# A change to a kernel

A Trainium2 kernel in Tile for eight cores. Each change is traced through the code before it is run; then its result is given, and at the end why.

## The inputs

From the reference program:

~~~python
kernel_name = 'mk_macaron_d1_jaxref_r8_0481f6'
_drawn_inputs = setup_float32
def setup_float32(seed: int=0):
    np.random.seed(seed)
    _w = jnp.asarray
    def _L0_attn_setup():
        import jax, jax.numpy as jnp
        import numpy as np
        key = jax.random.key(0)
        ks = jax.random.split(key, 6)
        B_, S, D, N = (8, 512, 128, 16)
        return {'x': jax.random.normal(ks[0], (B_, S, D), dtype=jnp.float32), 'A': jax.random.normal(ks[1], (N, N), dtype=jnp.float32), 'B': jax.random.normal(ks[2], (D, N), dtype=jnp.float32), 'C': jax.random.normal(ks[3], (N, D), dtype=jnp.float32), 'W_out': jax.random.normal(ks[4], (D, D), dtype=jnp.float32) * 0.02, 'b_out': jax.random.normal(ks[5], (D,), dtype=jnp.float32) * 0.02}
    _L0_attn_in = _L0_attn_setup()
    def _L0_ffn_setup():
        import jax, jax.numpy as jnp
        import numpy as np
        D_IN, D_HID = (128, 512)
        def _ternary(key, shape):
            return jax.random.randint(key, shape, -1, 2).astype(jnp.float32)
        def _tlin(x, w, s):
            return jnp.einsum('bsi,oi->bso', x, w) * s
        key = jax.random.key(0)
        ks = jax.random.split(key, 12)
        inv = lambda fan: 1.0 / np.sqrt(fan).astype(np.float32)
        return {'x': jax.random.normal(ks[0], (4, 256, D_IN), dtype=jnp.float32), 'w1_w': _ternary(ks[1], (D_HID, D_IN)), 'w1_s': jax.random.uniform(ks[2], (D_HID,), dtype=jnp.float32) * inv(D_IN), 'w2_w': _ternary(ks[3], (D_HID, D_IN)), 'w2_s': jax.random.uniform(ks[4], (D_HID,), dtype=jnp.float32) * inv(D_IN), 'h1_w': _ternary(ks[5], (D_HID, D_HID)), 'h1_s': jax.random.uniform(ks[6], (D_HID,), dtype=jnp.float32) * inv(D_HID), 'h2_w': _ternary(ks[7], (D_HID, D_HID)), 'h2_s': jax.random.uniform(ks[8], (D_HID,), dtype=jnp.float32) * inv(D_HID), 'w3_w': _ternary(ks[9], (D_IN, D_HID)), 'w3_s': jax.random.uniform(ks[10], (D_IN,), dtype=jnp.float32) * inv(D_HID)}
    _L0_ffn_in = _L0_ffn_setup()
    _d = {'L0_attn_x': _L0_attn_in['x'], 'L0_attn_A': _L0_attn_in['A'], 'L0_attn_B': _L0_attn_in['B'], 'L0_attn_C': _L0_attn_in['C'], 'L0_attn_W_out': _L0_attn_in['W_out'], 'L0_attn_b_out': _L0_attn_in['b_out'], 'L0_ffn_w1_w': _L0_ffn_in['w1_w'], 'L0_ffn_w1_s': _L0_ffn_in['w1_s'], 'L0_ffn_w2_w': _L0_ffn_in['w2_w'], 'L0_ffn_w2_s': _L0_ffn_in['w2_s'], 'L0_ffn_h1_w': _L0_ffn_in['h1_w'], 'L0_ffn_h1_s': _L0_ffn_in['h1_s'], 'L0_ffn_h2_w': _L0_ffn_in['h2_w'], 'L0_ffn_h2_s': _L0_ffn_in['h2_s'], 'L0_ffn_w3_w': _L0_ffn_in['w3_w'], 'L0_ffn_w3_s': _L0_ffn_in['w3_s']}
    _x0 = _d['L0_attn_x']
    _d['L0_attn_x'] = jax.random.normal(jax.random.fold_in(jax.random.key(0), 1), (8, 512, 128), dtype=_x0.dtype)
    del _x0
    return _d
def setup_float32(seed=0):
    import zlib
    import numpy as np
    out = dict(_drawn_inputs(seed))
    spreads = {}
    factors = {}
    for name, (base, spread) in spreads.items():
        noise = np.random.default_rng([zlib.crc32(name.encode()), seed]).standard_normal(out[name].shape)
        drawn = base * np.exp(spread * noise) if base else spread * noise
        out[name] = jnp.asarray(drawn.astype(out[name].dtype))
    for name, factor in factors.items():
        out[name] = (out[name] * factor).astype(out[name].dtype)
    return out
def setup_inputs():
    return {k: jnp.asarray(v).astype(jnp.bfloat16) for k, v in setup_float32(0).items()}
~~~

## The kernel

This version passes the check below.

~~~python
import concourse.bass as bass
from concourse import mybir
F32 = mybir.dt.float32
BF = mybir.dt.bfloat16
ACT = mybir.ActivationFunctionType
ALU = mybir.AluOpType
D = 128
S = 512
N = 16
L = 32
K = S // L
TR = 4
NT = L // TR
TT = K * TR
EPS = 1e-5
SPLIT = (0, 27)
RAW = 1
BIAS = 32
class Op:
    def __init__(self, eng, dur, fn, deps=(), prio=0.0, rel=0.0, alloc=None, frees=(), scan=False):
        self.eng, self.dur, self.fn, self.deps = eng, dur, fn, [d for d in deps if d is not None]
        self.prio, self.rel, self.alloc, self.frees, self.scan = prio, rel, alloc, frees, scan
        self.start = None
class Bank:
    def __init__(self, cls):
        self.cls, self.idx, self.users = cls, None, 0
WAIT = {"pe": 0.02, "act": 0.10, "dve": 0.12, "pool": 0.10}
LONG = {"pe": 0.02, "act": 0.12, "dve": 0.4, "pool": 0.6}
SLACK = {"pe": 0.005, "act": 0.03}
LAT = {"pe": 0.20, "act": 0.175, "dve": 0.145, "pool": 0.08}
def place(ops, banks, fill=None, fill_from=0.0):
    free = {e: 0.0 for e in LAT}
    spare_banks, quota = banks
    pool = [(0.0, b) for b in spare_banks]
    used = dict.fromkeys(quota, 0)
    for o in ops:
        o.left = sum(1 for d in o.deps if d.start is None)
        o.kids = []
        for bk in o.frees:
            bk.users += 1
    for o in ops:
        for d in o.deps:
            d.kids.append(o)
    ready = [o for o in ops if o.left == 0]
    done, held = [], []
    def at(o):
        t = o.rel
        for d in o.deps:
            lat = 0.0 if (d.eng == o.eng == "pe") else LAT[d.eng]
            t = max(t, d.start + d.dur + lat)
        return t
    for o in ready:
        o.at = at(o)
    while ready:
        guard = {}
        for o in ready:
            if o.scan:
                t = max(o.at, free[o.eng])
                guard[o.eng] = min(guard.get(o.eng, 1e9), t)
                if o.eng == "pe":
                    guard["act"] = min(guard.get("act", 1e9), t + o.dur + LAT["pe"])
                else:
                    guard["pe"] = min(guard.get("pe", 1e9), t + o.dur + LAT["act"])
        cand = []
        for o in ready:
            t = max(o.at, free[o.eng])
            if o.alloc is not None:
                if not pool or used[o.alloc.cls] >= quota[o.alloc.cls]:
                    continue
                t = max(t, min(pool)[0])
            g = guard.get(o.eng)
            if not o.scan and g is not None and t < g + 0.064 and t + o.dur > g + SLACK[o.eng]:
                t = g + (0.064 if o.eng == "act" else 0.012)
            cand.append((t, o.prio, o))
        t, _, o = min(cand, key=lambda c: c[:2])
        mine = [c for c in cand if c[2].eng == o.eng]
        t, p, o = min((c for c in mine if c[0] <= t + WAIT[o.eng] or c[1] < 48 and c[0] <= t + LONG[o.eng]),
                      key=lambda c: (c[1], c[0]))
        gap = [c for c in mine if c[0] + c[2].dur <= t + 0.02 and c[2] is not o]
        if gap:
            t, p, o = min(gap, key=lambda c: (c[1], c[0]))
        o.start = t
        free[o.eng] = t + o.dur
        if o.alloc is not None:
            m = min(pool)
            pool.remove(m)
            used[o.alloc.cls] += 1
            o.alloc.idx = m[1]
            o.alloc.begin = t
            held.append(o.alloc)
        for bk in o.frees:
            bk.users -= 1
            bk.end = max(getattr(bk, "end", 0.0), t + o.dur + LAT[o.eng])
            if bk.users == 0:
                pool.append((bk.end, bk.idx))
                used[bk.cls] -= 1
        ready.remove(o)
        done.append(o)
        for k in o.kids:
            k.left -= 1
            if k.left == 0:
                k.at = at(k)
                ready.append(k)
    assert len(done) == len(ops)
    pe = sorted((o for o in done if o.eng == "pe"), key=lambda o: o.start)
    extra = []
    for a, b in zip(pe, pe[1:]):
        t = a.start + a.dur
        while fill is not None and a.start > fill_from and b.start - t > 0.30:
            busy = {bk.idx for bk in held if bk.begin <= t + 0.01 and t < bk.end}
            spare = [i for i in spare_banks if i not in busy]
            back, ahead = (sum(max(0.0, min(o.start + o.dur, w + 3.4) - max(o.start, w)) for o in pe + extra)
                           for w in (t - 3.4, t))
            if spare and min(back, ahead) < 2.0:
                o = Op("pe", 0.23, lambda i=spare[0]: fill(i))
                o.start = t + 0.001
                extra.append(o)
            t += 0.40
    return sorted(done + extra, key=lambda o: o.start)
def input_shard_spec():
    return {"L0_attn_x": (("core_a", "core_b", "hbm"), None, None)}
def kernel(tc, ins, outs):
    nc = tc.nc
    x = ins["L0_attn_x"]
    out = outs[0]
    with tc.sbuf_pool(name="const", bufs=1) as cp, \
         tc.tile_pool(name="dr", bufs=1, space=bass.MemoryType.DRAM) as dp, \
         tc.psum_pool(name="ps", bufs=1) as pp:
        xs = cp.tile([128, NT // 2, D], BF, name="xs")
        xr = x[0].rearrange("(k m j) d -> k m j d", k=K, m=NT // 2)
        def load_x(m, eng):
            eng.dma_start(out=xs[:, m, :], in_=xr[:, m])
        def raw_T(name, c):
            w = ins[name]
            t = cp.tile([128, c, w.shape[0]], BF, name=name + "_t")
            nc.sync.dma_start_transpose(out=t[:] if c > 1 else t[:, 0, :], in_=w[:, :])
            return t
        def raw(name, eng):
            t = cp.tile([128, 4, 128], BF, name=name + "_r")
            eng.dma_start(out=t[:], in_=ins[name][:, :].rearrange("(p b) i -> p b i", b=4))
            return t
        def col(name, eng):
            t = cp.tile([128, 4], BF, name=name + "_c")
            eng.dma_start(out=t[:], in_=ins[name][:].rearrange("(p b) -> p b", b=4))
            return t
        def row(name, eng):
            s = ins[name]
            t = cp.tile([1, s.shape[0]], BF, name=name + "_r")
            eng.dma_start(out=t[:], in_=s[:].rearrange("(o d) -> o d", o=1))
            return t
        ones = cp.tile([128, 128], BF, name="ones")
        ident = cp.tile([128, 128], BF, name="ident")
        mhalf = cp.tile([128, 8], F32, name="mhalf")
        warm = cp.tile([128, 1], F32, name="warm")
        wrm = cp.tile([128, 512], BF, name="wrm")
        An = cp.tile([128, 128], BF, name="An")
        Cn = cp.tile([128, D], BF, name="Cn")
        Wo = cp.tile([D, D], BF, name="Wo")
        Cp = cp.tile([128, D], BF, name="Cp")
        BT = cp.tile([128, 128], BF, name="BT")
        hsA = cp.tile([128, NT, 2, K, TR], BF, name="hsA")
        hw = cp.tile([128, NT, K, TR], BF, name="hw")
        ne = cp.tile([128, K - 1], BF, name="ne")
        st0 = cp.tile([128, K + 1], BF, name="st0")
        st1 = cp.tile([128, K + 1], BF, name="st1")
        xnzA = cp.tile([128, NT, D], BF, name="xnzA")
        xnz = [xnzA[:, g, :] for g in range(NT)]
        stA = cp.tile([128, 20, 9], F32, name="stA")
        hqA = cp.tile([128, 2 * NT, 5, TT], BF, name="hqA")
        ET = mybir.EngineType
        with tc.manual_schedule(engines={ET.DVE, ET.Activation, ET.Pool, ET.SP}):
            load_x(0, nc.sync)
            w1s = col("L0_ffn_w1_s", nc.scalar)
            w2s = col("L0_ffn_w2_s", nc.gpsimd)
            w1n = raw("L0_ffn_w1_w", nc.sync)
            w2n = raw("L0_ffn_w2_w", nc.gpsimd)
            load_x(1, nc.sync)
            h1n = raw_T("L0_ffn_h1_w", 4)
            nc.vector.memset(ones[:], 1.0)
            nc.vector.memset(wrm[:], 1.0)
            nc.vector.memset(mhalf[:], -0.5)
            nc.scalar.activation(warm[:], mhalf[:, 0:1], ACT.Gelu)
            nc.gpsimd.affine_select(out=ident[:], in_=ones[:], pattern=[[-1, 128]], base=0, channel_multiplier=1,
                                    compare_op=ALU.is_equal, fill=0.0)
            h1s = row("L0_ffn_h1_s", nc.gpsimd)
            h2s = row("L0_ffn_h2_s", nc.gpsimd)
            w3s = row("L0_ffn_w3_s", nc.gpsimd)
            for t in [An, BT, stA]:
                nc.vector.memset(t[:], 0.0)
            nc.vector.memset(stA[:, :, 8:9], D * EPS)
            h2n = raw_T("L0_ffn_h2_w", 4)
            w3n = raw_T("L0_ffn_w3_w", 4)
            load_x(2, nc.sync)
            nc.sync.dma_start(out=BT[:, 0:N], in_=ins["L0_attn_B"][:, :])
            nc.sync.dma_start(out=An[0:N, 0:N], in_=ins["L0_attn_A"][:, :])
            load_x(3, nc.sync)
            for t in [Cn, Cp, hw, st0, st1, ne, xnzA]:
                nc.vector.memset(t[:], 0.0)
            nc.sync.dma_start(out=Cn[0:N, :], in_=ins["L0_attn_C"][:, :])
            nc.sync.dma_start(out=Wo[:], in_=ins["L0_attn_W_out"][:, :])
            nc.sync.dma_start(out=Cp[BIAS:BIAS + 1, :], in_=ins["L0_attn_b_out"][:].rearrange("(o d) -> o d", o=1))
        bank = [pp.tile([128, 512], F32, name=f"bank{i}") for i in range(8)]
        for i in range(27):
            nc.tensor.matmul(bank[7][:, 0:128], lhsT=ones[:], rhs=ones[:], start=True, stop=True)
        perm = ident[:].rearrange("p (k h r) -> p h k r", k=K, h=2)
        permc = cp.tile([128, 2, K, TR], BF, name="permc")
        AT = cp.tile([128, 128], BF, name="AT")
        CT = cp.tile([D, 128], BF, name="CT")
        WoT = cp.tile([D, D], BF, name="WoT")
        x1 = cp.tile([128, NT // 2, D], BF, name="x1")
        xnT = cp.tile([D, NT, TT], BF, name="xnT")
        xT1 = cp.tile([D, NT // 2, 2, K, TR], BF, name="xT1")
        xT2 = cp.tile([D, NT, TT], BF, name="xT2")
        x2 = cp.tile([128, NT // 2, D], F32, name="x2")
        WT = {n: cp.tile([128, c, b, 128], BF, name=n + "T")
              for n, c, b in (("w1", 1, 4), ("w2", 1, 4), ("h1", 4, 4), ("h2", 4, 4), ("w3", 4, 1))}
        ops = []
        T0 = 8.8
        RL = {"x0": 11.1, "w1": 12.0, "w1s": 11.45, "w2s": 11.4, "w2": 12.4, "x1": 12.55, "h1": 14.55, "h1s": 13.5,
              "h2": 16.6, "h2s": 14.55, "w3": 17.35, "w3s": 14.55, "A": 19.4, "x2": 18.25, "x3": 19.6}
        def op(eng, dur, fn, deps=(), prio=0.0, rel=0.0, **kw):
            o = Op(eng, dur, fn, deps, prio, max(0.0, rel - T0), **kw)
            ops.append(o)
            return o
        def v(bk, *shape):
            t = bank[bk.idx]
            n = 1
            for d_ in shape:
                n *= d_
            ap = t[:, 0:n]
            if len(shape) == 2:
                return ap.rearrange("p (a b) -> p a b", a=shape[0])
            if len(shape) == 3:
                return ap.rearrange("p (a b c) -> p a b c", a=shape[0], b=shape[1])
            return ap
        MM = 0.033
        idr = 10.8
        def prep(n, raw, sb, c, eng, rel, prio, deps=()):
            e = nc.vector if eng == "dve" else nc.gpsimd
            return op(eng, 0.335 if eng == "dve" else 1.107,
                      lambda: e.tensor_tensor(WT[n][:, c].rearrange("p b q -> p (b q)"), raw[:, c, :], sb[:], ALU.mult),
                      deps, prio, rel)
        def spread(r, rel, prio, cls):
            n = r.shape[1]
            bk = Bank(cls)
            return bk, op("pe", 0.27 * n / 512, lambda: nc.tensor.matmul(v(bk, n), lhsT=ones[0:1, :], rhs=r[:], start=True,
                                                                         stop=True), [], prio, rel, alloc=bk)
        def spread_s(name, r, rel, prio, scale=1.0):
            n = r.shape[1]
            t = cp.tile([128, n], BF, name=name + "_b")
            bk, o = spread(r, rel, prio, "zt")
            o = op("act", 0.05 + n / 1200, lambda: nc.scalar.activation(t[:], v(bk, n), ACT.Copy, scale=scale), [o], prio,
                   frees=[bk])
            return t, o
        def column(name, r, rel, prio):
            bk = Bank("zt")
            t = cp.tile([128, 4], F32, name=name + "_cf")
            def turn():
                for b in range(4):
                    nc.tensor.matmul(v(bk, 4)[:, b:b + 1], lhsT=r[:, b * 128:b * 128 + 128], rhs=ones[0:1, 0:1], start=True,
                                     stop=True)
            o = op("pe", 0.1, turn, [], prio, rel, alloc=bk)
            return t, op("dve", 0.071, lambda: nc.vector.tensor_copy(out=t[:], in_=v(bk, 4)), [o], prio, frees=[bk])
        def prep_T(n, w, c, rel, srel, prio, scale):
            bk = Bank("ab")
            dg = cp.tile([128, 4, 128], BF, name=n + "_dg")
            def diagonals(b0, b1):
                nc.vector.tensor_tensor(
                    dg[:, b0:b1, :], ident[:].rearrange("p (o q) -> p o q", o=1).to_broadcast([128, b1 - b0, 128]),
                    c[:, b0:b1].rearrange("p (b o) -> p b o", o=1).to_broadcast([128, b1 - b0, 128]), ALU.mult)
            def turn():
                for b in range(4):
                    nc.tensor.matmul(v(bk, 4, 128)[:, b, :], lhsT=w[:, b, :], rhs=dg[:, b, :], start=True, stop=True)
            o = op("dve", 0.602, lambda: diagonals(0, 4), [], prio, max(srel, idr))
            o = op("pe", 0.27, turn, [o], prio, rel, alloc=bk)
            wv = WT[n][:, 0].rearrange("i b q -> i (b q)").rearrange("i (p b) -> i b p", b=4)
            if n == "w1":
                return [op("act", 0.477, lambda: nc.scalar.copy(out=wv, in_=v(bk, 4, 128)), [o], prio, frees=[bk])]
            return [op("act", 0.264, lambda: nc.scalar.activation(wv[:, 0:2], v(bk, 4, 128)[:, 0:2], ACT.Copy, scale=scale), [o],
                       prio, frees=[bk]),
                    op("dve", 0.335, lambda: nc.vector.tensor_scalar(wv[:, 2:4], v(bk, 4, 128)[:, 2:4], scale, None, ALU.mult),
                       [o], prio, frees=[bk])]
        ohs = op("pool", 1.0, lambda: nc.gpsimd.tensor_copy(
            out=hsA[:].rearrange("p g h k r -> p (g h k r)"), in_=ident[:, BIAS:BIAS + 1].to_broadcast([128, NT * 2 * TT])),
            [], 70, 26.0)
        hqp = hqA[:].rearrange("p (i h) b t -> p h i b t", h=2)
        ohq = [op("pool", 0.6, lambda h=h: nc.gpsimd.memset(hqp[:, h, :, 4 * (1 - h), :], 0.0), [], 12, 12.2) for h in range(2)]
        lns = []
        def stats(src, sl, deps, prio, name, rel=0.0):
            i = len(lns)
            lns.append(name)
            mv = cp.tile([128, 2], F32, name="mv_" + name)
            rs = cp.tile([128, 1], F32, name="rs_" + name)
            o = op("dve", 0.2, lambda: nc.vector.bn_stats(out=stA[sl, i, 0:6], in_=src()), deps, prio, rel)
            o = op("dve", 0.078, lambda: nc.vector.bn_aggr(out=mv[sl, :], in_=stA[sl, i, :]), [o], prio)
            o = op("pool", 0.505, lambda: nc.gpsimd.tensor_tensor(rs[sl, :], mv[sl, 1:2], mhalf[sl, 0:1], ALU.pow), [o],
                   prio)
            return mv, rs, o
        def ln_pair(m, prio, rel):
            mv, rs, o = stats(lambda: xs[:, m, :], slice(0, 128), [], prio, f"p{m}", rel)
            xn = cp.tile([128, D], BF, name=f"xnp{m}")
            bk = Bank("zt")
            o = op("dve", 0.223, lambda: nc.vector.tensor_scalar(xn[:], xs[:, m, :], mv[:, 0:1], rs[:], ALU.subtract,
                                                                 ALU.mult), [o], prio)
            o = op("pe", 0.066, lambda: nc.tensor.matmul(v(bk, 2, K, TR), lhsT=xn[:], rhs=perm, start=True, stop=True),
                   [o], prio, idr, alloc=bk)
            return op("act", 0.158, lambda: nc.scalar.copy(out=xT1[:, m], in_=v(bk, 2, K, TR)), [o], prio, frees=[bk])
        def rows(gs):
            return slice((gs[0] % 2) * TT, (gs[-1] % 2) * TT + TT)
        def lnT(src, gs, dst, deps, prio, name, frees=(), psum=True):
            sl, n = rows(gs), len(gs)
            xn = xnz[gs[0]] if n == 1 else cp.tile([128, D], BF, name="xn_" + name)
            mv, rs, o = stats(src, sl, deps, prio, name)
            bk = Bank("zt")
            no = op("dve", 0.319 if psum else 0.256,
                    lambda: nc.vector.tensor_scalar(xn[sl, :], src(), mv[sl, 0:1], rs[sl, :], ALU.subtract, ALU.mult),
                    [o], prio, frees=frees)
            o = op("pe", n * MM, lambda: nc.tensor.matmul(v(bk, n * TT), lhsT=xn[:, :], rhs=ident[:, sl], start=True,
                                                          stop=True), [no], prio, alloc=bk)
            o = op("act", 0.05 + n * 0.054, lambda: nc.scalar.copy(out=dst, in_=v(bk, n * TT)), [o], prio, frees=[bk])
            return no, o
        def hidden(wname, wdeps, h, hdeps, dst, n, prio, raw=None):
            bk = Bank("h")
            mm = []
            for c in range(4):
                for b in range(4):
                    w = WT[wname][:, c, b, :] if raw is None else raw[0][:, c, b * 128:b * 128 + 128]
                    mm.append(op("pe", n * MM, lambda b=b, c=c, w=w: nc.tensor.matmul(
                        v(bk, 4, n * TT)[:, b, :], lhsT=w, rhs=h[:, c, :], start=(b == c == 0),
                        stop=(c == 3), skip_group_check=True),
                        [hdeps[c]] + ([wdeps[c]] if raw is None else []) + mm[-1:], prio,
                        rel=0.0 if raw is None else raw[1], alloc=None if mm else bk))
            res = []
            if raw is not None:
                return [op("act", 0.198, lambda b=b: nc.scalar.activation(
                    dst[:, b, :], v(bk, 4, n * TT)[:, b, :], ACT.Gelu, scale=raw[2][:, b:b + 1]),
                    mm + [raw[3]], prio, frees=[bk]) for b in range(4)]
            k = 2 * n
            for q in range(k):
                w = 4 // k
                res.append(op("act", 0.158, lambda q=q, w=w: nc.scalar.activation(
                    dst[:, q * w:q * w + w, :], v(bk, 4, n * TT)[:, q * w:q * w + w, :], ACT.Gelu),
                    mm, prio, frees=[bk]))
            return [res[c * k // 4] for c in range(4)]
        order = {}
        def ffn(gs, i, xT, xdep, pr, res=None):
            n = len(gs)
            w = n * TT
            prio = pr[0]
            if n == 1:
                ab = [Bank("ab")] * 2
                va = lambda: v(ab[0], 2, 4, w)[:, 0]
                vb = lambda: v(ab[0], 2, 4, w)[:, 1]
            else:
                ab = [Bank("ab"), Bank("ab")]
                va = lambda: v(ab[0], 4, w)
                vb = lambda: v(ab[1], 4, w)
            mms = []
            if "last" in order:
                xdep = [xdep, order["last"]]
            else:
                xdep = [xdep]
            for j, vv in ((0, va), (1, vb)):
                mm = []
                for b in range(4):
                    first = not mm and (j == 0 or n == 2)
                    mm.append(op("pe", n * MM, lambda j=j, b=b, vv=vv: nc.tensor.matmul(
                        vv()[:, b, :], lhsT=WT["w1" if j == 0 else "w2"][:, 0, b, :], rhs=xT, start=True, stop=True),
                        xdep + (wd1, wd2)[j] + (mm[-1:] or (mms[0][-1:] if mms else [])), prio,
                        alloc=ab[j] if first else None))
                mms.append(mm)
            order["last"] = mms[1][-1]
            th = cp.tile([128, 4, w], F32, name=f"th{i}")
            u = cp.tile([128, 4, w], F32, name=f"u{i}")
            h = cp.tile([128, 4, w], BF, name=f"h{i}")
            hg = cp.tile([128, 4, w], BF, name=f"hg{i}")
            k = 2 // n
            ths = [op("act", 0.158, lambda q=q: nc.scalar.activation(
                th[:, q * k:q * k + k, :], va()[:, q * k:q * k + k, :], ACT.Tanh, scale=0.5),
                mms[0] + (mms[1] if n == 1 else []), prio) for q in range(2 * n)]
            parts = 2 if i in SPLIT else 1
            uo, ho = [], []
            for q in range(parts):
                bl = slice(q * 4 // parts, (q + 1) * 4 // parts)
                uo.append(op("dve", 0.068 + 0.267 * n / parts, lambda bl=bl: nc.vector.scalar_tensor_tensor(
                    u[:, bl], th[:, bl], 1.0, va()[:, bl], ALU.add, ALU.mult), ths if parts == 1 else [ths[q]], prio,
                    frees=[ab[0]]))
            for q in range(parts):
                bl = slice(q * 4 // parts, (q + 1) * 4 // parts)
                ho.append(op("dve", 0.068 + 0.267 * n / parts, lambda bl=bl: nc.vector.tensor_tensor(
                    h[:, bl], u[:, bl], vb()[:, bl], ALU.mult), [uo[q]] + mms[1], prio, frees=[ab[1]]))
            prio = pr[1]
            o = hidden("h1", wdh1, h, [ho[c * parts // 4] for c in range(4)], hg[:], n, prio, (h1n, RL["h1"], scs[0], osc[0]) if i < RAW else None)
            prio = pr[2]
            if n == 1:
                t = hqA[:, gs[0] + (0 if res is not None else NT)]
                hp = gs[0] % 2
                dst = t[:, hp:hp + 4, :]
                lhs = lambda c: t[:, c:c + 2, :].rearrange("p a b -> p (a b)")
            else:
                hq = cp.tile([128, 4, w], BF, name=f"hq{i}")
                dst = hq[:]
                lhs = lambda c: hq[:, c, :]
            o = hidden("h2", wdh2, hg, o, dst, n, prio, (h2n, RL["h2"], scs[1], osc[1]) if i < RAW else None)
            prio = pr[3]
            z = Bank("zt")
            last = None
            if res is not None:
                o = o + [ohq[gs[0] % 2]]
                last = op("pe", 0.066, lambda: nc.tensor.matmul(v(z, D), lhsT=permc[:].rearrange("p h k r -> p (h k r)"),
                                                                rhs=xs[:, res, :], start=True, stop=False),
                          [o[0], operm], prio, alloc=z)
            for c in range(4):
                last = op("pe", 0.066, lambda c=c: nc.tensor.matmul(
                    v(z, D), lhsT=lhs(c), rhs=WT["w3"][:, c, 0, :],
                    start=(c == 0 and res is None), stop=(c == 3)),
                    [o[c], wd3] + o[4:] + ([last] if last else []), prio, alloc=None if last else z)
            return z, last
        wd1 = prep_T("w1", w1n, w1s, RL["w1"], RL["w1s"], 2, 1.0)
        lnp = {0: ln_pair(0, 4, RL["x0"])}
        wd2 = prep_T("w2", w2n, w2s, RL["w2"], RL["w2s"], 5, 0.5)
        scs, osc = zip(column("h1", h1s, RL["h1s"], 12), column("h2", h2s, RL["h2s"], 12))
        operm = op("dve", 0.102, lambda: nc.vector.tensor_copy(out=permc[:], in_=perm), [], 60, idr)
        h1b, o = spread_s("h1", h1s, RL["h1s"], 19)
        wdh1 = [prep("h1", h1n, h1b, c, "pool" if c > 1 else "dve", RL["h1"], 20, [o]) for c in range(4)]
        h2b, o = spread_s("h2", h2s, RL["h2s"], 29)
        wdh2 = [prep("h2", h2n, h2b, c, "pool" if c > 1 else "dve", RL["h2"], 30, [o]) for c in range(4)]
        w3b, o = spread_s("w3", w3s, RL["w3s"], 10, 0.5)
        wd3 = op("dve", 0.335, lambda: nc.vector.tensor_tensor(
            WT["w3"][:, :, 0, :], w3n[:], w3b[:].rearrange("p (o d) -> p o d", o=1).to_broadcast([128, 4, 128]), ALU.mult),
            [o], 10, RL["w3"])
        groups1 = [(g,) for g in range(NT)]
        groups2 = [(g,) for g in range(NT)]
        for m in range(1, NT // 2):
            lnp[m] = ln_pair(m, (0, 14, 20, 51)[m], RL[f"x{m}"])
        bA = Bank("zt")
        oA = op("pe", 0.066, lambda: nc.tensor.matmul(v(bA, 128), lhsT=An[:], rhs=ident[:], start=True, stop=True), [], 90,
                RL["A"], alloc=bA)
        oA = op("dve", 0.198, lambda: nc.vector.tensor_copy(out=AT[:], in_=v(bA, 128)), [oA], 90, frees=[bA])
        nt_done, x1_done = {}, {}
        for gi, gs in enumerate(groups1):
            m = gs[0] // 2
            sl = rows(gs)
            h0 = gs[0] % 2
            p1 = 19 if gi == 1 else 100 + 10 * gi
            z, o = ffn(gs, gi, xT1[:, m, h0:h0 + len(gs)].rearrange("d h k r -> d (h k r)"), lnp[m],
                       ((6, 7, 8, 9), (16, 17, 18, 19))[gi] if gi < 2 else [p1] * 4, m)
            dst = xnT[:, gs[0]:gs[0] + len(gs), :].rearrange("d g t -> d (g t)")
            n, o = lnT(lambda z=z, sl=sl: v(z, D)[sl, :], gs, dst, [o], (9, 19)[gi] if gi < 2 else p1, f"a{gi}", [z])
            x1o = op("act", 0.158, lambda z=z, sl=sl, m=m: nc.scalar.copy(out=x1[sl, m, :], in_=v(z, D)[sl, :]),
                     [n], 120 if gi < 2 else p1, frees=[z])
            for g in gs:
                nt_done[g], x1_done[g] = o, x1o
        bC, bW, bP = Bank("zt"), Bank("zt"), Bank("zt")
        oC = op("pe", 0.066, lambda: nc.tensor.matmul(v(bC, 128), lhsT=Cn[:], rhs=ident[:], start=True, stop=True), [], 190,
                34.0, alloc=bC)
        oC = op("dve", 0.198, lambda: nc.vector.tensor_copy(out=CT[:], in_=v(bC, 128)), [oC], 190, frees=[bC])
        oW = op("pe", 0.066, lambda: nc.tensor.matmul(v(bW, 128), lhsT=Wo[:], rhs=ident[:], start=True, stop=True), [], 190,
                34.5, alloc=bW)
        oW = op("dve", 0.198, lambda: nc.vector.tensor_copy(out=WoT[:], in_=v(bW, 128)), [oW], 190, frees=[bW])
        oP = op("pe", 0.066, lambda: nc.tensor.matmul(v(bP, 128), lhsT=CT[:], rhs=WoT[:], start=True, stop=True), [oC, oW],
                190, 35.0, alloc=bP)
        oP = op("dve", 0.198, lambda: nc.vector.tensor_copy(out=Cp[0:N, :], in_=v(bP, 128)[0:N, :]), [oP], 190, frees=[bP])
        def sbank(q):
            return bank[6 + q % 2][:, 0:TT].rearrange("p (k r) -> p k r", k=K)
        seq = [(0, g) for g in range(NT)] + [(1, g) for g in range(NT)]
        prev, pdep = st0[:, 0:K], oA
        ends, hs_done, hs_near = [], {}, {}
        for q, (final, g) in enumerate(seq):
            if q == NT:
                prev = st1[:, 0:K]
            ox = op("pe", MM, lambda q=q, g=g: nc.tensor.matmul(
                sbank(q), lhsT=BT[:], rhs=xnT[:, g, :], start=True, stop=False, skip_group_check=True),
                [nt_done[g]] + ([ends[q - 2]] if q >= 2 else []), 1 + 0.01 * q, 17.4)
            for r in range(TR):
                pdep = op("pe", 0.008, lambda q=q, r=r, prev=prev: nc.tensor.matmul(
                    sbank(q)[:, :, r], lhsT=AT[:], rhs=prev, start=False, stop=True, skip_group_check=True),
                    [ox, pdep, ohs if final else None], 0, scan=True)
                gi = [i_ for i_, gs in enumerate(groups2) if g in gs][0]
                buf = hsA[:, gi, g % 2, :, r] if final else hw[:, g, :, r]
                dst = st1[0:N, 1:K + 1] if q == NT - 1 and r == TR - 1 else buf[0:N]
                pdep = op("act", 0.064, lambda q=q, r=r, dst=dst: nc.scalar.activation(
                    dst, sbank(q)[0:N, :, r], ACT.Tanh), [pdep], 0, scan=True)
                prev = buf
                if r == TR - 2:
                    hs_near[g] = pdep
            ends.append(pdep)
            hs_done[g] = pdep
            if q == NT:
                second = pdep
        NG = len(groups2)
        ybufs = [dp.tile([8, len(gs), TT, D], BF, name=f"ybuf{i}") for i, gs in enumerate(groups2)]
        ys = [cp.tile([128, D], BF, name=f"y{i}") for i in range(NG)]
        ov = out[:, :, :].rearrange("b (k c q) d -> c (b k) (q d)", k=K, c=NT)
        fl = cp.tile([N, 1], F32, name="fl")
        fls = cp.tile([N, 8, 1], F32, name="fls")
        redo = cp.tile([1, 1], mybir.dt.int32, name="redo")
        ends2 = hsA[0:N, NT - 1, (NT - 1) % 2, 0:K - 1, TR - 1]
        ccs = []
        def send(i, gs):
            yv = ybufs[i][:].rearrange("s h t d -> s (h t) d")
            inc = ccs[0].remote_dma_broadcast_einops(yv, ys[i][rows(gs), :], remote_sem=ccs[0].sems[i], repeat="R p d -> S R p d")
            ccs[0].wait_inc(ccs[0].sems[i], inc, acquire=[ybufs[i][:]])
            for j, g in enumerate(gs):
                nc.sync.dma_start(out=ov[g], in_=ybufs[i][:, j].rearrange("b (k q) d -> b k (q d)", q=TR))
        for i, gs in enumerate(groups2):
            m = gs[0] // 2
            sl = rows(gs)
            pr = 300 + 10 * i
            ba = Bank("zt")
            o = op("pe", 0.066, lambda m=m, ba=ba: nc.tensor.matmul(
                v(ba, D), lhsT=ident[:], rhs=x1[:, m, :], start=True, stop=False),
                [x1_done[2 * m], x1_done[2 * m + 1], oP, hs_near[gs[-1]]],
                pr, 19.0, alloc=ba)
            o = op("pe", 0.066, lambda i=i, ba=ba: nc.tensor.matmul(
                v(ba, D), lhsT=hsA[:, i].rearrange("p h k r -> p (h k r)"), rhs=Cp[:], start=False, stop=True),
                [o, hs_done[gs[-1]]], pr)
            dst = xT2[:, gs[0]:gs[0] + len(gs), :].rearrange("d g t -> d (g t)")
            n, o = lnT(lambda ba=ba, sl=sl: v(ba, D)[sl, :], gs, dst, [o] + [nt_done[g] for g in gs], pr, f"b{i}", [ba])
            ox2 = op("act", 0.158, lambda ba=ba, sl=sl, m=m: nc.scalar.copy(out=x2[sl, m, :], in_=v(ba, D)[sl, :]),
                     [n], pr, frees=[ba])
            z, o = ffn(gs, 20 + i, dst, o, [pr] * 4)
            o = op("dve", 0.202, lambda i=i, m=m, z=z, sl=sl: nc.vector.tensor_tensor(
                ys[i][sl, :], v(z, D)[sl, :], x2[sl, m, :], ALU.add), [o, ox2], pr, frees=[z])
            op("pool", 0.1, lambda i=i, gs=gs: send(i, gs), [o], pr)
        bf = Bank("zt")
        o = op("dve", 0.1, lambda: nc.vector.tensor_tensor(ne[0:N, :], ends2, st1[0:N, 1:K], ALU.not_equal), [pdep], 450)
        o = op("pe", 0.01, lambda: nc.tensor.matmul(v(bf, K - 1), lhsT=ones[:], rhs=ne[:], start=True, stop=True), [o],
               450, alloc=bf)
        o = op("dve", 0.1, lambda: nc.vector.tensor_reduce(fl[:], v(bf, K - 1)[0:N], axis=mybir.AxisListType.X,
                                                           op=ALU.max), [o], 450, frees=[bf])
        finc = []
        op("pool", 0.1, lambda: finc.append(ccs[0].remote_dma_broadcast_einops(
            fls[:], fl[:], remote_sem=ccs[0].sems[NG], repeat="R p f -> S p R f")), [o], 450)
        def fill(i):
            nc.tensor.matmul(bank[i][:, 0:448], lhsT=wrm[:, 0:128], rhs=wrm[:, 0:448], start=True, stop=True)
        todo = place(ops, (range(6), {"ab": 2, "h": 2, "zt": 4}), fill, 3.0)
        cut = next(i for i, o in enumerate(todo) if o.scan and o.start >= second.start)
        with tc.manual_schedule(engines={ET.DVE, ET.PE, ET.Activation, ET.Pool}):
            for o in todo[:cut]:
                i = o.fn()
                if o.eng == "pool" and hasattr(i, "ins"):
                    behind = i.ins
        tc.hold_ready_signals([list(range(8))], behind)
        with tc.collective(replica_groups=[list(range(8))], shared_outs=[yb[:] for yb in ybufs] + [fls[:]],
                           sems=NG + 1) as cc:
            ccs.append(cc)
            with tc.manual_schedule(engines={ET.DVE, ET.PE, ET.Activation, ET.Pool}):
                for o in todo[cut:]:
                    o.fn()
                cc.wait_inc(cc.sems[NG], finc[0], acquire=[fls[:]])
                nc.vector.tensor_reduce(redo[:], fls[0:1].rearrange("p r f -> p (r f)"), axis=mybir.AxisListType.X,
                                        op=ALU.max)
        flag = nc.values_load(redo[:], min_val=0, max_val=N)
        with tc.If(flag > 0, preferred_fallthrough_block=False):
            st2 = cp.tile([128, K + 1], BF, name="st2")
            nc.vector.memset(st2[:], 0.0)
            def full_pass(src):
                pv = src[:, 0:K]
                for g in range(NT):
                    nc.tensor.matmul(sbank(g), lhsT=BT[:], rhs=xnT[:, g, :], start=True, stop=False,
                                     skip_group_check=True)
                    for r in range(TR):
                        nc.tensor.matmul(sbank(g)[:, :, r], lhsT=AT[:], rhs=pv, start=False, stop=True,
                                         skip_group_check=True)
                        nc.scalar.activation(hsA[0:N, g, g % 2, :, r], sbank(g)[0:N, :, r], ACT.Tanh)
                        pv = hsA[:, g, g % 2, :, r]
            nc.vector.tensor_copy(out=st2[0:N, 1:K], in_=ends2)
            full_pass(st2)
            nc.vector.tensor_tensor(ne[0:N, :], ends2, st2[0:N, 1:K], ALU.not_equal)
            nc.tensor.matmul(bank[0][:, 0:K - 1], lhsT=ones[:], rhs=ne[:], start=True, stop=True)
            more = cp.tile([1, 1], mybir.dt.int32, name="more")
            nc.vector.tensor_reduce(more[:], bank[0][0:1, 0:K - 1], axis=mybir.AxisListType.X, op=ALU.max)
            flag2 = nc.values_load(more[:], min_val=0, max_val=N)
            with tc.If(flag2 > 0):
                with tc.For_i(0, K - 2, 1):
                    nc.vector.tensor_copy(out=st2[0:N, 1:K], in_=ends2)
                    full_pass(st2)
            yr = [cp.tile([128, D], BF, name=f"yr{m}") for m in range(NT // 2)]
            yrb = [dp.tile([8, 2, TT, D], BF, name=f"yrbuf{m}") for m in range(NT // 2)]
            rst = cp.tile([128, 6], F32, name="rst")
            rmv = cp.tile([128, 2], F32, name="rmv")
            rrs = cp.tile([128, 1], F32, name="rrs")
            rxn = cp.tile([128, D], BF, name="rxn")
            rxT = cp.tile([128, 128], BF, name="rxT")
            rth = cp.tile([128, 4, 128], F32, name="rth")
            rh = [cp.tile([128, 4, 128], BF, name=f"rh{i}") for i in range(3)]
            for m in range(NT // 2):
                for h in range(2):
                    sl = slice(h * TT, h * TT + TT)
                    nc.tensor.matmul(bank[h][:, 0:D], lhsT=hsA[:, 2 * m + h].rearrange("p h k r -> p (h k r)"), rhs=Cp[:],
                                     start=True, stop=True)
                    nc.vector.tensor_tensor(x2[sl, m, :], bank[h][sl, 0:D], x1[sl, m, :], ALU.add)
                nc.vector.bn_stats(out=rst[:], in_=x2[:, m, :])
                nc.vector.bn_aggr(out=rmv[:], in_=rst[:])
                nc.vector.tensor_scalar(rmv[:, 1:2], rmv[:, 1:2], EPS, None, ALU.add)
                nc.gpsimd.tensor_tensor(rrs[:], rmv[:, 1:2], mhalf[:, 0:1], ALU.pow)
                nc.vector.tensor_scalar(rxn[:], x2[:, m, :], rmv[:, 0:1], rrs[:], ALU.subtract, ALU.mult)
                nc.tensor.matmul(bank[2][:, 0:128], lhsT=rxn[:], rhs=ident[:], start=True, stop=True)
                nc.vector.tensor_copy(out=rxT[:], in_=bank[2][:, 0:128])
                pa, pb = (bank[3 + i][:].rearrange("p (b t) -> p b t", b=4) for i in range(2))
                for b in range(4):
                    nc.tensor.matmul(pa[:, b, :], lhsT=WT["w1"][:, 0, b, :], rhs=rxT[:], start=True, stop=True)
                    nc.tensor.matmul(pb[:, b, :], lhsT=WT["w2"][:, 0, b, :], rhs=rxT[:], start=True, stop=True)
                nc.scalar.activation(rth[:], pa, ACT.Tanh, scale=0.5)
                nc.vector.scalar_tensor_tensor(rth[:], rth[:], 1.0, pa, ALU.add, ALU.mult)
                nc.vector.tensor_tensor(rh[0][:], rth[:], pb, ALU.mult)
                for j, wn in enumerate(("h1", "h2")):
                    ph = bank[5 + j][:].rearrange("p (b t) -> p b t", b=4)
                    for b in range(4):
                        for c in range(4):
                            nc.tensor.matmul(ph[:, b, :], lhsT=WT[wn][:, c, b, :], rhs=rh[j][:, c, :], start=(c == 0),
                                             stop=(c == 3))
                    nc.scalar.activation(rh[j + 1][:], ph, ACT.Gelu)
                for c in range(4):
                    nc.tensor.matmul(bank[7][:, 0:D], lhsT=rh[2][:, c, :], rhs=WT["w3"][:, c, 0, :], start=(c == 0),
                                     stop=(c == 3))
                nc.vector.tensor_tensor(yr[m][:], bank[7][:, 0:D], x2[:, m, :], ALU.add)
            with tc.collective(replica_groups=[list(range(8))], shared_outs=[yb[:] for yb in yrb], sems=NT // 2) as cc2:
                for m in range(NT // 2):
                    inc = cc2.remote_dma_broadcast_einops(yrb[m][:].rearrange("s h t d -> s (h t) d"), yr[m][:],
                                                          remote_sem=cc2.sems[m], repeat="R p d -> S R p d")
                    cc2.wait_inc(cc2.sems[m], inc, acquire=[yrb[m][:]])
                    for j in range(2):
                        nc.sync.dma_start(out=ov[2 * m + j], in_=yrb[m][:, j].rearrange("b (k q) d -> b k (q d)", q=TR))
~~~

## The check

Each version is built for the chip and then run in the instruction-level simulator with its race detector on. The run must end, and the outputs must be finite and agree with the reference within bounds. A version can fail by a data race, a semaphore race, a deadlock, NaN or inf, wrong values, a read of memory that it has not written, or a refusal by the build. The simulator fills memory that was never written with NaN and refuses most reads of bytes that still belong to an earlier tile. Tile gives a tile its slot at its first write; tiles of one tag take their slots in the order in which the code first writes them, while other ready work may be reordered; a deadlock over slots is found when the kernel is built. The race detector takes semaphore waits and drains, with what follows from them, as order. Queue order serves between TensorE's matmuls and transposes, except in the row-tile case below; on another engine it does not order a compute instruction's write after an earlier compute instruction's read, whatever the distance. It also counts as data races, when nothing orders them, two engines on one PSUM bank and 32-partition quadrant, reads included; two matmuls from different row tiles of one tiling mode into one bank and quadrant; and two Pool instructions in which different Q7 cores both read or both write the same 16 partitions, the cores being counted from each operand's start partition. A wait on an engine's compute instruction covers its earlier compute instructions. Most reads of SBUF or PSUM bytes last written under another tensor's name are refused, padding included.

## Change 1, to the kernel above

~~~diff
--- before.py
+++ after.py
@@ -28,6 +28,27 @@
 LONG = {"pe": 0.02, "act": 0.12, "dve": 0.4, "pool": 0.6}
 SLACK = {"pe": 0.005, "act": 0.03}
 LAT = {"pe": 0.20, "act": 0.175, "dve": 0.145, "pool": 0.08}
+SHIFT = [
+    -11.6, 116.2, 27.7, -46.6, 186.6, 187.7, 0, -299.3, 395.5, -35.5, 46.1, 35.8, 18.4, 29, 49.2, 55.6, 466.2, -89.1,
+    -1.6, 108.7, 51.5, 182, 15.4, 463.3, 15.4, -127.5, -60.2, -0.3, 199.1, -95.4, -200.3, 144.8, 439.2, 1711.1, -41,
+    0.4, 40.4, -10.4, -10.8, 1173.4, -175.7, 111.9, -57.7, -4.1, 644.9, 11, 0, 0, 93.5, -50.6, -3.9, 4.3, 2.8, -83.1,
+    55.5, -115.5, -4, 29.6, 779.4, 341, 324.2, 235.3, 9.8, -46.7, 170.4, -22.9, 2.3, 173.7, -81.5, -77.4, 15.8,
+    -44.8, 6.4, 12.6, 469, 0.4, 20.9, 37, 0, -168.6, -20.2, 3.4, 53.5, -17.8, -24.7, -326.9, 421.2, -108.5, 132.7,
+    56, 517.7, -129.3, 52.8, -174, -17.5, 0, 209.5, 164.6, -138, 0, -17.2, -8.8, 50.4, 5.3, 185.3, -252.8, 7.2, 51.7,
+    -183.2, 1028.8, -244.3, -3.1, -214.4, -3.3, 0, 9.2, -82, 7.5, 10.1, -22.8, -83.9, 0, -159.4, 279.7, 1.9, -2.1,
+    -145.9, -46.5, -8.6, -65, -83.2, 12.9, -54.8, -71.2, -162, -307.4, -28.4, 18, 39.7, -13.1, 108.4, -27.9, -42.8,
+    140.7, -20.8, -5.5, -50.7, 0, 2.9, 2.4, -429.1, -9.3, -44.2, -137.4, 49.3, 201.4, -91.6, 316.8, 12.1, -381.8,
+    84.4, 0, 238.6, -81.6, 241.2, 0, -8.1, 0.8, -45.6, 0, 2.6, 142.8, -181.3, -82.4, 60.6, 4.4, 85, -18, 66.8, -30.1,
+    -191.6, 85.2, 87.1, -3.7, -104.8, -2.7, 6.1, -32.6, -7.3, -28.3, 194.5, 48.8, -46.2, -131.3, 0, 213.5, -11.8,
+    -22.3, -0.4, -0.4, 11.8, -211.4, -1.1, -101.7, -12, 151, -27.2, -78.2, -73.1, 10.9, 25.3, 3.2, 74.3, 0, 2.6, 5.2,
+    0.9, -21.3, -79.9, 119.6, 14, -58, 2.6, 4.9, -163.4, 0, 227.9, 0.8, -46.6, 30.6, -100.3, 24.5, 14.3, -8.9,
+    -209.7, -134.7, 89.5, 0, 2.2, -9.6, 138.4, 6.6, 651.1, 77.5, -2.2, -47.4, 169.1, 26.3, 235.6, 132.2, 17, 25.9,
+    -39, -16.4, 546, 96.5, 12, 25.4, 17.8, 72.9, 344.6, 490.1, -78.4, -92.9, -224.5, -16.2, 21, 0, -154.6, 4.5,
+    251.7, -7.6, 9.5, 94.3, 0, -77.8, 60.8, -62.7, 262.5, 17.2, 186.6, -226.5, 14.7, 240.6, 18.7, -62.4, -119.4,
+    13.8, 23.4, 0, 29.1, 23.5, 1.6, 148.2, 304.4, 1, 118.8, 153.8, 23.7, -185, 27.9, -48.5, -112.1, 228, 58.9, 0, 93,
+    -93.4, -18, -159.3, 127.9, 1.2, 57.9, -267, -38, 0.3, 436.7, 18.8, 1.6, 202.9, 124.8, -12.3, 304, 18.8, 275.2,
+    -31.5, -116.5, 0, 232.8, -21.1, 117.5, -231.8, 7.5, 100.5, 0, 36.2, 0, -1495, -2.1, 85.3, -206.5,
+]
 def place(ops, banks, fill=None, fill_from=0.0):
     free = {e: 0.0 for e in LAT}
     spare_banks, quota = banks
@@ -414,7 +435,7 @@
                 last = op("pe", 0.066, lambda c=c: nc.tensor.matmul(
                     v(z, D), lhsT=lhs(c), rhs=WT["w3"][:, c, 0, :],
                     start=(c == 0 and res is None), stop=(c == 3)),
-                    [o[c], wd3] + o[4:] + ([last] if last else []), prio, alloc=None if last else z)
+                    [o[min(c + 1 - hp, 3)], wd3] + o[4:] + ([last] if last else []), prio, alloc=None if last else z)
             return z, last
         wd1 = prep_T("w1", w1n, w1s, RL["w1"], RL["w1s"], 2, 1.0)
         lnp = {0: ln_pair(0, 4, RL["x0"])}
@@ -534,6 +555,11 @@
             fls[:], fl[:], remote_sem=ccs[0].sems[NG], repeat="R p f -> S p R f")), [o], 450)
         def fill(i):
             nc.tensor.matmul(bank[i][:, 0:448], lhsT=wrm[:, 0:128], rhs=wrm[:, 0:448], start=True, stop=True)
+        kinds = {}
+        for o in ops:
+            kind = kinds.setdefault((o.fn.__code__.co_firstlineno, o.prio), len(kinds))
+            if not o.scan:
+                o.prio += SHIFT[kind]
         todo = place(ops, (range(6), {"ab": 2, "h": 2, "zt": 4}), fill, 3.0)
         cut = next(i for i, o in enumerate(todo) if o.scan and o.start >= second.start)
         with tc.manual_schedule(engines={ET.DVE, ET.PE, ET.Activation, ET.Pool}):
~~~

### Trace

1. The diff, hunk by hunk.
   - `SHIFT`: a Python list of floats placed before `place`. It touches no buffer, bank or semaphore.
   - In `ffn`, the chain of w3 matmuls: the dependency `o[c]` becomes `o[min(c + 1 - hp, 3)]`. It concerns `hqA`, the ACT writes of the h2 stage and the z bank.
   - After `fill`: `kinds` numbers each distinct (line, priority) pair, and `o.prio += SHIFT[kind]` is applied to non-scan ops. This can alter the issue order on PE, ACT, DVE and Pool, the bank numbers, the `fill` positions, `cut` and `behind`.

2. Is `SHIFT` long enough? By printed line, the entries number 18, 17, 19, 17, 18, 19, 18, 17, 17, 20, 17, 19, 18, 18, 18, 17, 20, 18, 16, a total of 341.
   - Setup kinds: `ohs` and `ohq` 2; w1 3; ln_pair 0 6; w2 4; `column` 2 (h1 and h2 share priority 12); `operm` 1; spread and prep of h1 3 and of h2 3; w3 spread 2; `wd3` 1; ln_pair 1 to 3 18; A 2. The sum is 47.
   - Phase 1, gi=0: 4 in the gate, 2 and 2 hidden, 2 in z, 6 in `lnT`, 1 for x1, so 17 (64). gi=1: 16, since its x1 copy shares priority 120 (80).
   - gi=2: p1=120, both hidden calls share kinds, and the x1 copy again shares 120, so 14 (94). gi=3 to 7: 15 each (169).
   - C, Wo and product: 6 (175). Scans: 16 `ox` priorities plus 2 (193).
   - Phase 2: 2 + 6 + 1 + 7 + 1 + 1 = 18 per group, 8 groups (337). The tail at 450: 4.
   The total is 341, the last index is 340, and the lookup never overruns.

3. Is `hp` defined where the new index uses it? It is set under `if n == 1`, and `groups1` and `groups2` hold only one-element tuples. The list `o` has 4 entries, plus one `ohq` entry when `res` is given; `min(..., 3)` keeps the index in 0 to 3.

4. Does the new index name the right producers? `dst = t[:, hp:hp + 4, :]`, and `lhs(c)` reads slots c and c+1.
   - hp=0: slot s holds block s and slot 4 is zero from `ohq`. c=0 reads blocks 0 and 1, and its dependency is o[1]. c=1 reads blocks 1 and 2 and waits on o[2]. c=3 reads block 3 and the zero slot, and waits on o[3].
   - hp=1: slot 0 is zero and slot s holds block s-1. c=0 reads the zero slot and block 0, waiting on o[0]; c=3 reads blocks 2 and 3, waiting on o[3].
   For group 0 the raw path gives four ACT ops, so the o[c+1] edge is real. For the other groups o is r0, r0, r1, r1; at hp=0 and c=1 the old edge named r0 although block 2 comes from r1. The new edge places both writers ahead of the read in the emitted order. Earlier blocks are covered by the `last` chain.

5. Are the zero slots written before phase 2, where `ohq` is not in o? Phase 2 needs scan results of the final pass. Those follow all eight `nt_done`, and each phase 1 z chain carries `o[4:]` for its parity. `hqA` slots are g and NT+g, each used once. The order holds under any priority.

6. Can a new priority move a reader before its writer? `place` readies an op only when `left == 0`, and `at` puts it after each dependency's start plus its positive duration.
   - AT: `pdep` starts at `oA`. hsA: `ohs` is in the final scan's dependencies. st1: `pdep` chains from q=7 to q=8.
   - permc: `operm`. Cp: `oP`. x1: both `x1_done` of the pair. x2: `ox2` before the last add. WT w3: `wd3`.
   - WT w1 and w2: in each gate matmul's list. Column scales: `raw[3]`.
   Constants such as ident, mhalf, xnzA and stA are emitted before all ops. No printed read depends on priority alone.

7. Are accumulation groups still whole? The Trainium skill's PSUM page says that a first matmul's flag clears the bits of a whole bank for the quadrants written. The hidden matmuls chain through `mm[-1:]`, with start only at b=c=0. z chains through `last`, and ba's second matmul follows its first. On banks 6 and 7, `ox` waits for `ends[q - 2]`. Each group owns its bank until all `frees` users are placed, so a reorder cannot put another start inside it.

8. Could `fill` hit a live bank? It excludes banks with `bk.begin <= t + 0.01 and t < bk.end`, using the intervals of this same placement. A bank allocated later is started by its own owner after the fill on PE; a bank already ended has its readers emitted first. The result is discarded.

9. Can `place` run out of banks? Quotas are ab 2, h 2, zt 4 over six banks.
   - ffn 0 may hold one ab while its second half awaits w2's prep, which needs an ab. The next ffn waits on `order["last"]`, so the second ab remains.
   - An h bank drains through ACT; raw acts need the column's zt bank, freed by one DVE copy.
   - A z bank drains through DVE, Pool and ACT without another allocation, once `wd3` is done. Four z banks held before the w3 spread would starve it. The spread is releasable at 14.55, and `WAIT` for PE is 0.02, so an idle PE takes it even at a bad priority, long before four groups have passed h2.
   - ba waits on `hs_near`, later than all phase 1 banks.

10. Do `cut` and the collective survive? `second` is the last ACT of q=8. `send` and the flag broadcast descend from `hs_done` of final groups or the last `pdep`, so they start after it and `ccs[0]` exists. Pool ops such as the LN powers precede `cut`, so `behind` is set. All cores build one order, so each core broadcasts i before it waits on `sems[i]`. The counts of `sems` are untouched.

11. Pool neighbours: odd-group powers use partitions 64 to 127, while ln_pair powers, preps and `ohs` span 128. The GPSIMD page says that consecutive Pool instructions are no barrier between cores. A reorder could put such a pair side by side. Many have a DVE or PE chain between them; `ohs` against an odd power has no explicit edge here. The generated waits are not printed, so this stays a residual risk rather than a finding.

12. Weighing: the length matches exactly, the dependency edit adds needed edges, and order follows dependencies rather than priority. The riskiest access is the read of slot c+1 in `lhs(c)`, closed by `o[min(c + 1 - hp, 3)]`. The remaining doubts are Pool adjacency and bank starvation, both possible only. The forecast is a pass.

Verdict before the run: it passes the check (chance of passing: 88 in 100).

### Result

The version passed the check.

## Why change 1 passed

A near version read memory that it had not written, or went out of bounds:

~~~text
concourse.bass_interp.WorkerFailure: Worker process crashed during simulation: 1 (exit code 1), 2 (exit code 1), 3 (exit code 1), 4 (exit code 1), 5 (exit code 1), 6 (exit code 1), 7 (exit code 1), 8 (exit code 1)
Worker 1 raised RuntimeError: Attempt to read data for sbuf tensor hqA_120 (id: 24) accessed memory that's partially uninitialized
(The other workers' errors are in this exception's `raised`, and on stderr.)
~~~

From that version to this one (the hunks that bear on the fault; one other is left out):

~~~diff
--- before.py
+++ after.py
@@ -436,5 +436,5 @@
                     v(z, D), lhsT=lhs(c), rhs=WT["w3"][:, c, 0, :],
                     start=(c == 0 and res is None), stop=(c == 3)),
-                    [o[c], wd3] + o[4:] + ([last] if last else []), prio, alloc=None if last else z)
+                    [o[min(c + 1 - hp, 3)], wd3] + o[4:] + ([last] if last else []), prio, alloc=None if last else z)
             return z, last
         wd1 = prep_T("w1", w1n, w1s, RL["w1"], RL["w1s"], 2, 1.0)
~~~

The riskiest place is the read `lhs(c)`, which takes slots c and c+1 of `hqA`. With `hp` 0 and one-element groups that use two Gelu instructions, `o` is r0, r0, r1, r1, yet c=1 reads blocks 1 and 2 and block 2 is written by r1. The old edge `o[c]` therefore named only r0. Nothing in `place` then kept r1 ahead of the c=1 matmul; it came first only where the chosen order happened to put it first. For the raw group 0, with four Gelu ops, every c below 3 had the same gap.

Tile derives its waits from the order in which the code emits accesses, so a matmul emitted before the Gelu reads bytes not yet written. `o[min(c + 1 - hp, 3)]` names the writer of the higher block, and the chain through `last` covers the lower one.

The near version kept `o[c]`; its one other difference is a hunk that is not printed. Its message, "sbuf tensor hqA_120 ... partially uninitialized", names the very buffer, which only `lhs(c)` reads in the printed code. The message does not name the matmul, but at `hp` 1 `o[c]` already named the writer of the higher block, so the gap exists only at `hp` 0. The unshifted kernel also has `o[c]`; there the placed order protected it. The deciding rule comes from the code (emission order and dependency list) together with the message.

On a chip. No chip run of this version is shown, and a pass in the simulator leaves that open.

The trace in hindsight. The forecast was right. Step 4 decided it: it matched slots c and c+1 to their Gelu writers for both parities and found the old edge one block short. Step 2's recount holds: 341 entries against 341 kinds, with 47 before the first feed-forward, 175 after the C and Wo products, 337 after phase 2 and 4 in the tail. Step 11 rested on generated waits that are not printed, and step 9's claim about the w3 spread rested on an estimate of the placement rather than a run of it. The pass settles both doubts for the simulator: the build found no starvation and no Pool pair was reported.

To carry over. When priorities in a list scheduler are changed, check that each op's dependency list names the writers of every slice its operand spans, since a missing edge can be hidden by the old order.
